# A change to a kernel

A Trainium2 kernel in raw Bass. Each change is traced through the code before it is run; then its result is given, and at the end why.

## The inputs

From the reference program:

~~~python
kernel_name = 'mk_gnn_preln_d4_gnn_r8_5c3e33'
~~~

The reference program's inputs, by name, type and shape:

~~~text
x: float32 [12500, 64]
src: int32 [212500]
dst: int32 [212500]
edge_type_65: int32 [212500]
edge_weight: float32 [212500]
edge_weight_n2: float32 [212500]
L0_gnn_W: float32 [2, 65, 64, 64]
L0_gnn_root: float32 [2, 64, 64]
L0_gnn_bias: float32 [2, 64]
L0_gnn_res_W: float32 [2, 64, 64]
L0_gnn_res_b: float32 [2, 64]
L1_gnn_W: float32 [64, 64]
L1_gnn_b: float32 [64]
L1_gnn_deg_coeff: float32 [2]
L1_gnn_coeff_param: float32 [3]
L1_gnn_scale_param: float32 [1]
L2_gnn_W: float32 [64]
L2_gnn_a: float32 [128]
L3_gnn_W: float32 [64, 64]
L3_gnn_b: float32 [64]
~~~

## The kernel

This version passes the check below. Parts that the changes do not touch are left out, as marked.

~~~python
from contextlib import ExitStack
import concourse.bass as bass
from concourse import mybir
ALU = mybir.AluOpType
ACT = mybir.ActivationFunctionType
AX = mybir.AxisListType
F32 = mybir.dt.float32
BF16 = mybir.dt.bfloat16
I32 = mybir.dt.int32
U16 = mybir.dt.uint16
ENG = mybir.EngineType
P = 128
D = 64
N = 12500
NB = -(-N // P)
NLAST = N - (NB - 1) * P
E = 212500
# ... lines 18 to 23 stand in the diff
NT = -(-E // P)
TC = -(-TT // P)
WIDE = D + 4
BESIDE_COUNT = 42
SC = 25
LN_EPS = 1e-5
class Count:
    def __init__(self):
        self.now = 0
    def up(self, by=1):
        self.now += by
        return by
def cast_rows(ap, n):
    return ap.broadcast_to([n, ap.shape[1]])
class Signals:
# ... lines 39 to 42 left out
    def new(self, name):
        self.held.append(self.nc.alloc_semaphore(name))
        return self.held[-1]
# ... lines 46 to 49 left out
signals = Signals()
class Step:
    def __init__(self, g, slot, half):
        self.g, self.slot, self.half = g, slot, half
# ... lines 54 to 59 left out
    def first(self):
        return isinstance(self.g, int) and self.g == 0
# ... lines 62 to 81 left out
def wait_positive(eng, sem, value):
    if isinstance(value, int) and value <= 0:
        return
    eng.wait_ge(sem, value)
def load_blocks(nc, engine, row, g, width=WIDE):
    _, values = nc.values_load_multi_w_load_instructions(
        row[:, bass.ds(g * G, G)], engines=[engine], min_val=0, max_val=(NB - 1) * width,
        skip_runtime_bounds_check_because="the row is clipped to the last block when it is made")
    return values
def edge_pass(nc, name, kind, c, rec, f_index, f_local, acc, aw, table=None, tw=0,
              own=None, ow=0, own_row=None, acc_row=None, beside=None):
# ... lines 93 to 101 left out
        def sb(n, shape, dt=F32):
            return ctx.enter_context(nc.sbuf_tensor(f"{name}_{n}", shape, dt))
# ... lines 104 to 108 left out
        sums = [ps(f"sums{s}", [P, banks, 512]) for s in range(2)]
# ... lines 110 to 161 left out
                def _(pool):
                    beside["pool"](pool)
# ... lines 164 to 290 left out
                        dve.tensor_scalar(small[:, 4, :], small[:, 3, :], 0.0, c["coeff"][:, 0:1], ALU.max, ALU.mult).then_inc(weighed, 1)
                        dve.tensor_scalar(small[:, 5, :], small[:, 3, :], 0.0, c["coeff"][:, 1:2], ALU.min, ALU.mult).then_inc(weighed, 1)
# ... lines 293 to 333 left out
    halves = (slice(0, NB // 2), slice(NB // 2, NB))
    with ExitStack() as ctx:
        stat = ctx.enter_context(nc.sbuf_tensor(f"{name}_stat", [P, 3, NB], F32))
        done = signals.new(f"{name}_done")
# ... lines 338 to 343 left out
            def _(act):
                for k, half in enumerate(halves):
                    act.wait_ge(done, 3 + k)
                    nc.scalar.activation(tmp[:, half, 0:D], h[:, half, :], ACT.Square).then_inc(squared, 1)
                act.wait_ge(done, 7)
                nc.scalar.activation(stat[:, 1, :], stat[:, 1, :], ACT.Sqrt).then_inc(rooted, 1)
# ... lines 350 to 368 left out
def times_weights(nc, name, c, h, w2, f, consume, k):
    pairs = NB // 2
    with ExitStack() as ctx:
# ... lines 372 to 376 left out
        copied, turned, turned_out, product, used, copy_turn = (
            signals.new(f"{name}_{n}") for n in names)
        with nc.Block() as block:
            @block.scalar
            def _(act):
# ... lines 382 to 386 left out
                def step(s):
# ... lines 388 to 390 left out
                    nc.scalar.copy(ht[s.slot][:, :], tp[s.slot][:, 0:P]).then_inc(turned_out, 1)
                over_pairs(act, step)
            @block.tensor
            def _(pe):
                def step(s):
                    pe.wait_ge(copied, s.g + 1)
# ... lines 397 to 399 left out
                    wait_positive(pe, used, (s.g - 1) * k)
# ... lines 401 to 406 left out
            def _(dve):
                def step(s):
# ... lines 409 to 446 stand in the diff
        "turned": signals.new(f"{name}_turned"),
        "fed": signals.new(f"{name}_fed"),
# ... lines 449 to 451 left out
    buf = [ctx.enter_context(nc.sbuf_tensor(f"{name}_buf{s}", [P, 2, YW], F32))[:, :, :] for s in range(YB - 2)]
    buf += [spare[:, k * 2 * YW:(k + 1) * 2 * YW].rearrange("p (b w) -> p b w", b=2) for k in range(2)]
    tp = ctx.enter_context(nc.psum_tensor(f"{name}_tp", [P, 2, 2, P], BF16))
    out = [ctx.enter_context(nc.psum_tensor(f"{name}_out{s}", [P, 2, 512], F32)) for s in range(2)]
    turned_out = signals.new(f"{name}_turned_out")
# ... lines 457 to 465 stand in the diff
        def transposes(s):
# ... lines 467 to 472 left out
        def step(s):
            if not s.last(1, pairs):
                transposes(s.next())
# ... lines 476 to 484 stand in the diff
                    mm = pe.matmul(o, other, w13[:, at], start=False, stop=True)
# ... lines 486 to 488 left out
    def act_program(act, feed=None):
        def turn_out(s):
            act.wait_ge(turned, s.g + 1)
            wait_positive(act, product, (s.g - 1) * YC)
            nc.scalar.copy(ht[s.slot][:, :, :, :], tp[:, :, :, :]).then_inc(turned_out, 1)
        def step(s):
# ... lines 495 to 498 left out
            for q in range(YC):
# ... lines 500 to 506 stand in the diff
        turn_out(Step(0, 0, 0))
        over_pairs(act, step)
    def sp_program(sp):
        def step(s):
# ... lines 511 to 525 stand in the diff
                    a, b = half * (NB // 2), (half + 1) * (NB // 2)
                    sp.dma_start(table.rearrange("(b p) d -> p b d", p=P)[:, a:b, :], tile[:, a:b, :]).then_inc(stored, 16)
                sp.wait_ge(stored, 32)
def make_records(nc, c, src, dst, etype, ew, ew2, deg_coeff, rec_a, rec_b, key_a, key_b, falls, scratch):
    with ExitStack() as ctx:
        def sb(n, shape, dt=F32):
            return ctx.enter_context(nc.sbuf_tensor(f"rec_{n}", shape, dt))
        def sem(n):
            return signals.new(f"rec_{n}")
        s_i, d_i, t_i = (scratch[0:EP, k * EC:(k + 1) * EC].bitcast(I32) for k in range(3))
        n_i = sb("whole", [EP, EC], I32)
        w1, w2 = sb("w1", [EP, EC]), sb("w2", [EP, EC])
        dc = sb("dc", [P, 2])
        neg = sb("neg", [EP, EC])
        after = sb("after", [EP, 1], I32)
        loaded, done, exps = sem("loaded"), sem("done"), sem("exps")
        ra, rb = rec_a[0:EP, 0:EC, :], rec_b[0:EP, 0:EC, :]
        n = Count()
        with nc.Block() as block:
            @block.sync
            def _(sp):
                for to, of in ((s_i, src), (d_i, dst), (t_i, etype), (w1, ew), (w2, ew2)):
                    sp.dma_start(to[:, :], of.rearrange("(p c) -> p c", c=EC)).then_inc(loaded, 16)
                sp.dma_start(dc[:, :], cast_rows(deg_coeff.rearrange("(a d) -> a d", a=1), P)).then_inc(loaded, 16)
                with nc.allow_non_contiguous_dma(reason="one value of each partition, once"):
                    sp.dma_start(after[0:EP - 1, :], dst.rearrange("(p c) -> p c", c=EC)[1:EP, 0:1]).then_inc(loaded, 16)
            @block.vector
            def _(dve):
# ... lines 554 to 556 left out
                dve.wait_ge(loaded, 112)
# ... lines 558 to 560 left out
                done_all()
                dve.tensor_tensor(neg[:, :], neg[:, :], w2[:, :], ALU.min).then_inc(done, n.up())
# ... lines 563 to 569 stand in the diff
                done_all()
                dve.tensor_reduce(falls[:, 0:1], rb[:, 0:EC - 1, 3], AX.X, ALU.add).then_inc(done, n.up())
# ... lines 572 to 576 left out
                dve.tensor_single_scalar(n_i[:, :], s_i[:, :], P - 1, ALU.bitwise_and).then_inc(done, n.up())
# ... lines 578 to 581 left out
                dve.tensor_single_scalar(n_i[:, :], s_i[:, :], 7, ALU.logical_shift_right).then_inc(done, n.up())
                done_all()
                dve.tensor_copy(key_b[:, :], n_i[:, :]).then_inc(done, n.up())
                dve.tensor_tensor(rb[:, :, 3], s_i[:, :], d_i[:, :], ALU.not_equal).then_inc(done, n.up())
# ... lines 586 to 594 left out
            def _(act):
                act.wait_ge(done, 4)
                nc.scalar.activation(neg[:, :], neg[:, :], ACT.Exp).then_inc(exps, 1)
                act.wait_ge(exps, 1)
                nc.scalar.activation(neg[:, :], neg[:, :], ACT.Ln, bias=1.0).then_inc(exps, 1)
class Chain:
    def __init__(self, name):
        self.sem, self.now = signals.new(name), 0
    def wait(self, eng):
        wait_positive(eng, self.sem, self.now)
    def up(self, by=1):
        self.now += by
        return by
def count_blocks(dve, c, t, key, k):
    before = k.now
# ... lines 610 to 619 left out
    before = k.now
# ... lines 621 to 639 left out
        dve.tensor_scalar(t["after"][0:NB, :], t["iota_t"][0:NB, q * QT:(q + 1) * QT], t["end_col"][0:NB, :], None,
                          ALU.is_ge).then_inc(compared, 1)
# ... lines 642 to 653 left out
        def sb(n, shape, dt=F32):
            return ctx.enter_context(nc.sbuf_tensor(f"begin_{n}", shape, dt))
        whole, last_i = sb("whole", [P, NB], I32), sb("last_i", [P, NB], I32)
        first, last, ends, some = (sb(n, [P, NB]) for n in ("first", "last", "ends", "some"))
# ... lines 658 to 662 left out
        stored, counted, prefixed, compared, tiled, chose, found, iotas = (
            signals.new(f"begin_{n}") for n in
            ("stored", "counted", "prefixed", "compared", "tiled", "chose", "found", "iotas"))
        with nc.Block() as block:
            @block.sync
            def _(sp):
                tail = (NT + 1) * P - E
                sp.dma_start(lin[0:E, :].rearrange("(p c) f -> p (c f)", c=EC),
                             rec_a[0:EP, 0:EC, :].rearrange("p c f -> p (c f)")).then_inc(stored, 16)
                sp.dma_start(lin[E:(NT + 1) * P, :].rearrange("(p r) f -> p (r f)", r=2), pad[0:tail // 2, 0:8]).then_inc(stored, 16)
                sp.wait_ge(stored, 32)
            @block.gpsimd
            def _(pool):
                pool.iota(t["iota_t"], [[1, TC * P]], base=0, channel_multiplier=0,
                          allow_small_or_imprecise_dtypes=True).then_inc(iotas, 1)
                pool.iota(number[:, :], [[P, TC]], base=0, channel_multiplier=1,
                          allow_small_or_imprecise_dtypes=True).then_inc(iotas, 1)
# ... lines 680 to 692 left out
                dve.memset(t["ones_e"], 1.0).then_inc(k.sem, k.up())
# ... lines 694 to 738 left out
def order_a_by_scatter(nc, c, t, key_a, place, rec_a, lin, unsorted, before_row, start_row):
# ... lines 740 to 746 left out
    def places(dve):
        dve.tensor_tensor(t["base"][0:EP, :], start_row[0:EP, :], before_row[0:EP, :], ALU.add).then_inc(k.sem, k.up())
        k.wait(dve)
        dve.tensor_scalar(t["base"][0:EP, :], t["base"][0:EP, :], -1.0, None, ALU.add).then_inc(k.sem, k.up())
        k.wait(dve)
        find_places(dve, c, t, key_a, place, k, turn)
        k.wait(dve)
        dve.tensor_copy(t["whole"], place).then_inc(k.sem, k.up())
    with nc.Block() as block:
        @block.vector
        def _(dve):
            if_unsorted(dve, places)
    with ExitStack() as moving:
        act_s, pool_s = scatter_records(nc, moving, "move_a", rec_a, t["whole"], lin, 0, EC // SC)
        with nc.Block() as block:
            @block.scalar
            def _(act):
                if_unsorted(act, act_s)
            @block.gpsimd
            def _(pool):
                if_unsorted(pool, pool_s)
def read_items(nc, c, lin, item, rec_a, tiles_a, beta):
    K = TC * 4
    with ExitStack() as ctx:
        got = ctx.enter_context(nc.sbuf_tensor("items", [P, TC, P * 4], F32))
        tp = [ctx.enter_context(nc.psum_tensor(f"items_tp{s}", [P, 4, P], F32)) for s in range(2)]
        read = [signals.new(f"items_read{s}") for s in range(TC)]
        turned, taken, named = (signals.new(f"items_{n}") for n in ("turned", "taken", "named"))
        rows = lin.rearrange("(t e) f -> t (e f)", e=P)
        with nc.Block() as block:
            @block.gpsimd
            def _(pool):
                for q in range(TC):
                    pool.indirect_dma_start(got[:, q, :], None, rows,
                                            bass.IndirectOffsetOnAxis(ap=item[:, q:q + 1], axis=0)).then_inc(read[q], 16)
            @block.tensor
            def _(pe):
                for q in range(TC):
                    pe.wait_ge(read[q], 16)
                    wait_positive(pe, taken, q - 1)
                    fields = got[:, q, :].rearrange("p (e f) -> p e f", f=4)
                    for f in range(4):
                        mm = pe.transpose(tp[q % 2][:, f, :], fields[:, :, f], c["ident"][:, :])
                    mm.then_inc(turned, 1)
            @block.scalar
            def _(act):
                for q in range(TC):
                    act.wait_ge(turned, q + 1)
                    n = min(P, TT - q * P)
                    nc.scalar.copy(rec_a[:, q * P:q * P + n, :], tp[q % 2][:, :, 0:n].rearrange("p f t -> p t f")).then_inc(taken, 1)
            @block.vector
            def _(dve):
                dve.wait_ge(taken, TC)
                dve.scalar_tensor_tensor(out=rec_a[:, :, 2], in0=tiles_a[:, :], scalar=-float(P), in1=rec_a[:, :, 2],
                                         op0=ALU.mult, op1=ALU.add).then_inc(named, 1)
                dve.wait_ge(named, 1)
                dve.tensor_scalar(tiles_a[32:64, :], tiles_a[32:64, :], float(WIDE), None, ALU.mult).then_inc(named, 1)
def order_b_places(nc, block, dve_first, c, t, key, place, tiles_b, counts_ps, m):
    k = m["chain"]
    def dve_program(dve):
        dve_first(dve)
        count_blocks(dve, c, t, key, k)
        k.wait(dve)
        dve.sem_inc(m["counted"], 1)
        dve.wait_ge(m["prefixed"], 1)
        dve.tensor_scalar(t["tiles_i"][:, :], counts_ps[:, 1, 0:NB], float(P - 1), None, ALU.add).then_inc(k.sem, k.up())
        k.wait(dve)
        dve.tensor_single_scalar(t["tiles_i"][:, :], t["tiles_i"][:, :], 7, ALU.logical_shift_right).then_inc(k.sem, k.up())
        k.wait(dve)
        dve.tensor_copy(t["tiles"][:, :], t["tiles_i"][:, :]).then_inc(k.sem, k.up())
        k.wait(dve)
        dve.tensor_tensor_scan(t["ends"][:, :], c["ones"][:, 0:NB], t["tiles"][:, :], 0.0, ALU.mult, ALU.add).then_inc(k.sem, k.up())
        k.wait(dve)
        dve.tensor_tensor(t["base"][:, :], t["ends"][:, :], t["tiles"][:, :], ALU.subtract).then_inc(k.sem, k.up())
        k.wait(dve)
        dve.tensor_scalar(t["base"][:, :], t["base"][:, :], float(P), -1.0, ALU.mult, ALU.add).then_inc(k.sem, k.up())
        k.wait(dve)
        dve.tensor_tensor(t["base"][0:EP, :], t["base"][0:EP, :], counts_ps[0:EP, 0, 0:NB], ALU.add).then_inc(k.sem, k.up())
# ... lines 825 to 828 left out
        dve.tensor_copy(t["whole"], place).then_inc(k.sem, k.up())
        k.wait(dve)
        dve.tensor_single_scalar(place_i, t["whole"], P - 1, ALU.bitwise_and).then_inc(k.sem, k.up())
# ... lines 832 to 844 left out
    at = [ctx.enter_context(nc.sbuf_tensor(f"{name}_at{s}", [EP, SC], I32)) for s in range(2)]
# ... lines 846 to 849 left out
        copy = eng.copy if eng.engine == ENG.Activation else eng.tensor_copy
# ... lines 851 to 870 left out
    whole = ctx.enter_context(nc.sbuf_tensor(f"{name}_whole", [P, 2, D], F32))
    split, turn = signals.new(f"{name}_split"), signals.new(f"{name}_feed_turn")
    K = 6
# ... lines 874 to 900 left out
        width = pad.shape[1]
        rows = table.rearrange("(p t) f -> p (t f)", p=P)
        with nc.Block() as block:
            @block.sync
            def _(sp):
                for k in range(TT * 4 // width):
                    sp.dma_start(rows[:, k * width:(k + 1) * width], pad[:, :]).then_inc(filled, 16)
                sp.wait_ge(filled, TT * 4 // width * 16)
def load_order(nc, name, table, rec):
    with ExitStack() as ctx:
        loaded = signals.new(f"{name}_loaded")
        with nc.Block() as block:
            @block.sync
            def _(sp):
                sp.dma_start(rec[:, :, :].rearrange("p t f -> p (t f)"),
                             table.rearrange("(p t) f -> p (t f)", p=P)).then_inc(loaded, 16)
                sp.wait_ge(loaded, 16)
def in_a_row(nc, name, ops):
    with ExitStack() as ctx:
        done = signals.new(f"{name}_done")
        with nc.Block() as block:
            @block.vector
            def _(dve):
                for k, (who, op) in enumerate(ops):
                    if who == "v":
                        wait_positive(dve, done, k)
                        op().then_inc(done, 1)
            @block.scalar
            def _(act):
                for k, (who, op) in enumerate(ops):
                    if who == "a":
                        wait_positive(act, done, k)
                        op().then_inc(done, 1)
def gnn_kernel(nc, x, src, dst, edge_type_65, edge_weight, edge_weight_n2, L0_gnn_W, L0_gnn_root, L0_gnn_bias,
               L0_gnn_res_W, L0_gnn_res_b, L1_gnn_W, L1_gnn_b, L1_gnn_deg_coeff, L1_gnn_coeff_param,
# ... lines 936 to 942 stand in the diff
    with ExitStack() as ctx:
        def sb(n, shape, dt=F32):
            return ctx.enter_context(nc.sbuf_tensor(n, shape, dt))
        h = sb("h", [P, NB * D])
        rec_a = sb("rec_a", [P, TT, 4])
        rec_b = sb("rec_b", [P, TT, 4])
        acc = sb("acc", [P, NB * WIDE])
        tab = sb("tab", [P, NB * WIDE])
        tiles_a = sb("tiles_a", [P, TT], I32)
        tiles_b = sb("tiles_b", [P, TT], I32)
        c = {n: sb(n, [P, P]) for n in ("ident", "iota", "lower", "ones")}
        c["ident_b"] = sb("ident_b", [P, P], BF16)
# ... lines 955 to 961 stand in the diff
                   (("b_cos", D), ("w_att", D), ("a_att", 2 * D), ("b_out", D), ("cp", 3), ("sp", 1))}
        pad_a, pad_b = sb("pad_a", [P, 176]), sb("pad_b", [P, 176])
        acc3 = acc[:, :].rearrange("p (b w) -> p b w", w=WIDE)
        tab3 = tab[:, :].rearrange("p (b w) -> p b w", w=WIDE)
        h3 = h[:, :].rearrange("p (b d) -> p b d", d=D)
        with ExitStack() as inner:
            col = inner.enter_context(nc.sbuf_tensor("col", [P, 1], F32))
            loaded, made, cleared, iotas = (signals.new(n) for n in
                                            ("c_loaded", "c_made", "c_cleared", "c_iotas"))
            with nc.Block() as block:
                @block.gpsimd
                def _(pool):
                    pool.iota(c["iota"][:, :], [[1, P]], base=0, channel_multiplier=0,
                              allow_small_or_imprecise_dtypes=True).then_inc(iotas, 1)
                    pool.iota(col[:, :], [[1, 1]], base=0, channel_multiplier=1,
                              allow_small_or_imprecise_dtypes=True).then_inc(iotas, 1)
# ... lines 978 to 991 left out
                def _(sp):
                    n = Count()
                    def load(to, of):
                        sp.dma_start(to, of).then_inc(loaded, n.up(16))
                    sp.wait_ge(cleared, 1)
                    load(h3[:, 0:NB - 1, :], x[0:(NB - 1) * P, :].rearrange("(b p) d -> p b d", p=P))
# ... lines 998 to 1006 stand in the diff
                    for l in range(2):
                        load(biases[l][:, 0:D], cast_rows(L0_gnn_bias[l:l + 1, :], P))
# ... lines 1009 to 1012 left out
                    sp.wait_ge(loaded, n.now)
        cp, sc = rows_of["cp"], rows_of["sp"]
        in_a_row(nc, "coefficients", [
# ... lines 1016 to 1025 left out
            ("v", lambda: v.tensor_scalar(coeff[:, 6:7], sc[:, :], 0.0, None, ALU.max)),
            ("v", lambda: v.tensor_tensor(coeff[:, 3:4], coeff[:, 6:7], coeff[:, 7:8], ALU.add)),
# ... lines 1028 to 1054 stand in the diff
            "is_b": is_b, "ones_e": ones_e, "rank": acc[0:EP, 2 * EC:3 * EC],
            "whole": tab[0:EP, 0:EC].bitcast(I32), "whole2": tab[0:EP, EC:2 * EC].bitcast(I32),
# ... lines 1057 to 1063 stand in the diff
                                      ("base", [P, NB], F32), ("count", [EP, NB], F32), ("diag", [P, NB], F32),
                                      ("end_col", [P, 1], F32), ("after", [P, QT], F32)):
                    t[n_] = inner.enter_context(nc.sbuf_tensor(f"sort_{n_}", shape, dt))
                counts_ps = inner.enter_context(nc.psum_tensor("counts_ps", [P, 2, 512], F32))
                with ExitStack() as first:
                    falls = first.enter_context(nc.sbuf_tensor("falls", [EP, 2], F32))
                    unsorted = first.enter_context(nc.sbuf_tensor("unsorted", [P, 1], I32))
                    item = first.enter_context(nc.sbuf_tensor("item", [P, TC], I32))
                    before_row, start_row = (first.enter_context(nc.sbuf_tensor(n_, [P, NB], F32)) for n_ in ("before_row", "start_row"))
                    make_records(nc, c, src, dst, edge_type_65, edge_weight, edge_weight_n2, L1_gnn_deg_coeff,
                                 rec_a, rec_b, key_a, key_b, falls, tab)
                    order_a_begins(nc, c, t, key_a, falls, rec_a, lin_a, pad_a, tiles_a, item, unsorted, counts_ps,
                                   before_row, start_row)
                    order_a_by_scatter(nc, c, t, key_a, spare[0:EP, 0:EC], rec_a, lin_a, unsorted, before_row, start_row)
                    read_items(nc, c, lin_a, item, rec_a, tiles_a, None)
# ... lines 1079 to 1086 stand in the diff
                    m["chain"] = chain = Chain("sort_b_steps")
                    dve_b, pe_b = order_b_places(
                        nc, None, lambda dve: dve.memset(t["ones_e"], 1.0).then_inc(chain.sem, chain.up()),
                        c, t, key_b, place_b, tiles_b, counts_ps, m)
                    with nc.Block() as block:
                        @block.gpsimd
                        def _(pool):
                            pool_y(pool)
                        @block.sync
                        def _(sp):
                            sp_y(sp)
                        @block.scalar
                        def _(act):
                            act_y(act)
                        @block.tensor
                        def _(pe):
                            pe_b(pe, pe_y)
                        @block.vector
                        def _(dve):
                            dve_b(dve)
                signals.clear()
            with ExitStack() as moving:
                stage_s, pool_s = scatter_records(nc, moving, "move_b0", rec_b, place_b.bitcast(I32), order_b, 0, BESIDE_COUNT)
                edge_pass(nc, "count", "count", c, rec_a, 0, 2, acc, R, acc_row=tiles_a[32:33, :],
                          beside={"act": stage_s, "pool": pool_s})
            in_a_row(nc, "counts", [
                ("v", lambda: v.tensor_reduce(inv_deg[:, :], acc3[:, :, 0:R], AX.X, ALU.add)),
                ("v", lambda: v.tensor_scalar(s_src[:, :], inv_deg[:, :], 1.0, None, ALU.max)),
                ("a", lambda: a.activation(s_src[:, :], s_src[:, :], ACT.Sqrt)),
# ... lines 1116 to 1123 stand in the diff
            edge_pass(nc, "typed0", "typed", c, rec_a, 0, 2, acc, D, table=typed_table, tw=D, own=tab, ow=R,
                      own_row=row_a, acc_row=row_a)
# ... lines 1126 to 1144 stand in the diff
                feed_turn = signals.new("y1_feed_turn")
                def feed(act, s):
# ... lines 1147 to 1150 left out
                    for n_, of in enumerate((acc, tab)):
                        of = of[:, bass.ds(s.g * P, P)].bitcast(BF16).rearrange("p (b w) -> p b w", w=P)
                        ins = act.copy(pair[:, :, n_, :], of)
                    ins.then_inc(y["fed"], 1)
                with nc.Block() as block:
                    @block.sync
                    def _(sp):
                        sp_y(sp)
                    @block.scalar
                    def _(act):
                        act_y(act, feed)
                    @block.tensor
                    def _(pe):
                        pe_y(pe)
# ... lines 1165 to 1170 stand in the diff
        load_order(nc, "load_b", order_b, rec_b)
# ... lines 1172 to 1174 left out
        xt = sb("xt", [P, NB * D])
        x3 = xt[:, :].rearrange("p (b d) -> p b d", d=D)
        with ExitStack() as inner:
            cleared, loaded = (signals.new(n) for n in ("x_cleared", "x_loaded"))
            with nc.Block() as block:
                @block.vector
                def _(dve):
                    dve.memset(xt[:, (NB - 1) * D:NB * D], 0.0).then_inc(cleared, 1)
                @block.sync
                def _(sp):
                    sp.wait_ge(cleared, 1)
# ... lines 1186 to 1192 stand in the diff
            return ap.unsqueeze(2).broadcast_to([P, NB, n])
        signals.clear()
        normalize(nc, "norm1", x3, h3, acc3)
        with ExitStack() as inner:
            def consume(dve, s, res, used):
                to = tab[:, bass.ds(s.g * (2 * WIDE), 2 * WIDE)].rearrange("p (b w) -> p b w", w=WIDE)[:, :, 0:D]
                dve.tensor_tensor(to, res, rows_of["b_cos"][:, :].unsqueeze(1).broadcast_to([P, 2, D]), ALU.add).then_inc(used, 1)
# ... lines 1200 to 1206 left out
        store_table(nc, "cos_table", tab3, node_table, WIDE)
# ... lines 1208 to 1217 stand in the diff
        in_a_row(nc, "att_begin", [
# ... lines 1219 to 1228 left out
        in_a_row(nc, "att_end", [
            ("v", lambda: v.tensor_scalar(acc3[:, :, D], acc3[:, :, D], 1e-37, None, ALU.max)),
            ("v", lambda: v.reciprocal(s_src[:, :], acc3[:, :, D])),
# ... lines 1232 to 1239 stand in the diff
        normalize(nc, "norm3", x3, h3, acc3)
# ... lines 1241 to 1265 stand in the diff
            with nc.Block() as block:
                @block.sync
                def _(sp):
                    sp.dma_start(out[0:(NB - 1) * P, :].rearrange("(b p) d -> p b d", p=P), x3[:, 0:NB - 1, :]).then_inc(stored, 16)
                    sp.dma_start(out[(NB - 1) * P:N, :], x3[0:NLAST, NB - 1, :]).then_inc(stored, 16)
                    sp.wait_ge(stored, 32)
# ... lines 1272 to 1289 left out
~~~

## The check

Each version is built for the chip and then run in the instruction-level simulator with its race detector on. The run must end, and the outputs must be finite and agree with the reference within bounds. A version can fail by a data race, a semaphore race, a deadlock, NaN or inf, wrong values, a read of memory that it has not written, or a refusal by the build. The simulator fills memory that was never written with NaN and refuses most reads of bytes that still belong to an earlier tile.

## Change 1, to the kernel above

~~~diff
--- before.py
+++ after.py
@@ -18,6 +18,7 @@
 EP = 125
 EC = E // EP
 R = 65
+RT = R + 2
 G = 8
 NG = -(-((E + NB * (P - 1)) // P) // (2 * G)) * 2
 TT = NG * G
@@ -409,38 +410,52 @@
                     dve.wait_ge(product, s.g + 1)
                     consume(dve, s, out[s.slot][:, :, 0:f], used)
                 over_pairs(dve, step)
-YW = 416
-YC = R * D // YW
+YW = 7 * D
+YC = -(-RT * D // YW)
 YB = 4
-assert YW * YC == R * D and YC % 2 == 0 and 2 * YC % YB == 0
-def split_weights(nc, name, w, parts):
-    HT = -(-R // 2)
+assert YC % 2 == 0 and 2 * YC % YB == 0
+def split_weights(nc, name, w, root, res, parts, first=None):
+    HT = -(-RT // 4)
     with ExitStack() as ctx:
-        tile = ctx.enter_context(nc.sbuf_tensor(f"{name}_whole", [P, HT * D], F32))
-        loaded, done = signals.new(f"{name}_loaded"), signals.new(f"{name}_done")
+        tile = [ctx.enter_context(nc.sbuf_tensor(f"{name}_whole{s}", [P, HT * D], F32)) for s in range(2)]
+        loaded = [signals.new(f"{name}_loaded{s}") for s in range(2)]
+        done, copied = signals.new(f"{name}_done"), signals.new(f"{name}_copied")
         w11, w22, w13 = parts
-        halves = ((0, HT), (HT, R))
+        pieces = [(k, k % 2, k * HT, min((k + 1) * HT, RT)) for k in range(4)]
+        assert pieces[3][2] < R
+        K = 4
         with nc.Block() as block:
             @block.sync
             def _(sp):
-                for k, (a, b) in enumerate(halves):
-                    wait_positive(sp, done, 5 * k)
+                for k, s, a, b in pieces:
+                    if k >= 2:
+                        sp.wait_ge(done, K * (k - 1))
+                    types = min(b, R) - a
                     for to in (0, D):
-                        sp.dma_start(tile[to:to + D, 0:(b - a) * D].rearrange("k (r o) -> k r o", r=b - a),
-                                     w[a:b].rearrange("r k o -> k r o")).then_inc(loaded, 16)
+                        sp.dma_start(tile[s][to:to + D, 0:types * D].rearrange("k (r o) -> k r o", r=types),
+                                     w[a:a + types].rearrange("r k o -> k r o")).then_inc(loaded[s], 16)
+                        if b == RT:
+                            sp.dma_start(tile[s][to:to + D, types * D:(types + 1) * D], root).then_inc(loaded[s], 16)
+                            sp.dma_start(tile[s][to:to + D, (types + 1) * D:(types + 2) * D], res).then_inc(loaded[s], 16)
+            @block.scalar
+            def _(act):
+                for k, s, a, b in pieces:
+                    act.wait_ge(done, K * k + 1)
+                    nc.scalar.copy(w13[0:D, a * D:b * D], w11[0:D, a * D:b * D]).then_inc(copied, 1)
             @block.vector
             def _(dve):
-                for k, (a, b) in enumerate(halves):
-                    at, of = slice(a * D, b * D), slice(0, (b - a) * D)
-                    dve.wait_ge(loaded, 32 * (k + 1))
-                    dve.tensor_copy(w11[:, at], tile[:, of]).then_inc(done, 1)
-                    dve.wait_ge(done, 5 * k + 1)
-                    dve.tensor_copy(w13[0:D, at], w11[0:D, at]).then_inc(done, 1)
-                    dve.tensor_tensor(tile[:, of], tile[:, of], w11[:, at], ALU.subtract).then_inc(done, 1)
-                    dve.wait_ge(done, 5 * k + 3)
-                    dve.tensor_copy(w22[:, at], tile[:, of]).then_inc(done, 1)
-                    dve.wait_ge(done, 5 * k + 4)
-                    dve.tensor_tensor(w13[D:P, at], tile[D:P, of], w22[D:P, at], ALU.subtract).then_inc(done, 1)
+                if first is not None:
+                    first(dve)
+                for k, s, a, b in pieces:
+                    at, whole = slice(a * D, b * D), tile[s][:, 0:(b - a) * D]
+                    dve.wait_ge(loaded[s], 32 * (k // 2 + 1) + (64 if b == RT else 0))
+                    dve.tensor_copy(w11[:, at], whole).then_inc(done, 1)
+                    dve.wait_ge(done, K * k + 1)
+                    dve.tensor_tensor(whole, whole, w11[:, at], ALU.subtract).then_inc(done, 1)
+                    dve.wait_ge(done, K * k + 2)
+                    dve.tensor_copy(w22[:, at], whole).then_inc(done, 1)
+                    dve.wait_ge(done, K * k + 3)
+                    dve.tensor_tensor(w13[D:P, at], whole[D:P, :], w22[D:P, at], ALU.subtract).then_inc(done, 1)
 def typed_rows(nc, ctx, name, c, parts, table, spare):
     y = {
         "pair": [ctx.enter_context(nc.sbuf_tensor(f"{name}_pair{s}", [P, 2, 2, P], BF16)) for s in range(2)],
@@ -457,9 +472,11 @@
     product = signals.new(f"{name}_product")
     taken = signals.new(f"{name}_taken")
     stored = [signals.new(f"{name}_stored{s}") for s in range(YB)]
-    dram = table.rearrange("(b p r) d -> p b (r d)", p=P, r=R)
+    dram = table.rearrange("(b p r) d -> p b (r d)", p=P, r=RT)
     pairs = NB // 2
     w11, w22, w13 = parts
+    def columns(q):
+        return slice(q * YW, min((q + 1) * YW, RT * D))
     def buffer_of(s, q):
         return (s.slot * YC + q) % YB, (s.slot * YC + q) // YB
     def pe_program(pe):
@@ -476,9 +493,9 @@
             pe.wait_ge(turned_out, s.g + 1)
             for q in range(YC):
                 wait_positive(pe, taken, s.g * YC + (q - 1))
-                at = slice(q * YW, (q + 1) * YW)
+                at = columns(q)
                 for j in range(2):
-                    o = out[q % 2][:, j, 0:YW]
+                    o = out[q % 2][:, j, 0:at.stop - at.start]
                     first, other = ht[s.slot][:, j, 0, :], ht[s.slot][:, j, 1, :]
                     pe.matmul(o, first, w11[:, at], start=True, stop=False)
                     pe.matmul(o, first, w22[:, at], start=False, stop=False)
@@ -500,7 +517,8 @@
                 b, uses = buffer_of(s, q)
                 wait_positive(act, stored[b], s.half * (16 * (2 * YC // YB)) + 16 * uses)
                 act.wait_ge(product, s.g * YC + (q + 1))
-                nc.scalar.copy(buf[b], out[q % 2][:, :, 0:YW]).then_inc(taken, 1)
+                w = columns(q).stop - columns(q).start
+                nc.scalar.copy(buf[b][:, :, 0:w], out[q % 2][:, :, 0:w]).then_inc(taken, 1)
         if feed is not None:
             feed(act, Step(0, 0, 0))
             feed(act, Step(1, 1, 0))
@@ -511,15 +529,20 @@
             for q in range(YC):
                 b, _ = buffer_of(s, q)
                 sp.wait_ge(taken, s.g * YC + (q + 1))
-                sp.dma_start(dram[:, bass.ds(s.g * 2, 2), q * YW:(q + 1) * YW], buf[b]).then_inc(stored[b], 16)
+                at = columns(q)
+                sp.dma_start(dram[:, bass.ds(s.g * 2, 2), at], buf[b][:, :, 0:at.stop - at.start]).then_inc(stored[b], 16)
         over_pairs(sp, step)
         for b in range(YB):
             sp.wait_ge(stored[b], 16 * -(-(pairs * YC - b) // YB))
     return y, pe_program, act_program, sp_program
-def store_table(nc, name, tile, table, width):
+def store_table(nc, name, tile, table, width, beside=None):
     with ExitStack() as ctx:
         stored = signals.new(f"{name}_stored")
         with nc.Block() as block:
+            if beside is not None:
+                @block.vector
+                def _(dve):
+                    beside()
             @block.sync
             def _(sp):
                 for half in range(2):
@@ -563,7 +586,7 @@
                 dve.tensor_copy(ra[:, :, 1], s_i[:, :]).then_inc(done, n.up())
                 dve.tensor_copy(ra[:, :, 2], d_i[:, :]).then_inc(done, n.up())
                 dve.tensor_copy(ra[:, :, 3], t_i[:, :]).then_inc(done, n.up())
-                dve.scalar_tensor_tensor(out=ra[:, :, 0], in0=s_i[:, :], scalar=float(R), in1=t_i[:, :],
+                dve.scalar_tensor_tensor(out=ra[:, :, 0], in0=s_i[:, :], scalar=float(RT), in1=t_i[:, :],
                                          op0=ALU.mult, op1=ALU.add).then_inc(done, n.up())
                 dve.tensor_tensor(rb[:, 0:EC - 1, 3], d_i[:, 0:EC - 1], d_i[:, 1:EC], ALU.is_gt).then_inc(done, n.up())
                 dve.tensor_tensor(falls[0:EP - 1, 1:2], d_i[0:EP - 1, EC - 1:EC], after[0:EP - 1, :], ALU.is_gt).then_inc(done, n.up())
@@ -936,7 +959,7 @@
                L1_gnn_scale_param, L2_gnn_W, L2_gnn_a, L3_gnn_W, L3_gnn_b, out):
     signals.start(nc)
     v, a = nc.vector, nc.scalar
-    typed_table = nc.dram_tensor("typed_table", [NB * P * R, D], F32).ap()
+    typed_table = nc.dram_tensor("typed_table", [NB * P * RT, D], F32).ap()
     node_table = nc.dram_tensor("node_table", [NB * P, WIDE], F32).ap()
     lin_a = nc.dram_tensor("lin_a", [(NT + 1) * P, 4], F32).ap()
     order_b = nc.dram_tensor("order_b", [P * TT, 4], F32).ap()
@@ -955,7 +978,6 @@
         c["coeff"] = coeff = sb("coeff", [P, 8])
         s_src = sb("s_src", [P, NB])
         inv_deg = sb("inv_deg", [P, NB])
-        root_res = [sb(f"root_res{l}", [P, 2 * D]) for l in range(2)]
         biases = [sb(f"biases{l}", [P, 2 * D]) for l in range(2)]
         w_cos, w_out = sb("w_cos", [P, D]), sb("w_out", [P, D])
         rows_of = {n: sb(n, [P, k]) for n, k in
@@ -998,9 +1020,6 @@
                     load(h3[0:NLAST, NB - 1, :], x[(NB - 1) * P:N, :])
                     for half in range(2):
                         at = slice(half * D, half * D + D)
-                        for l in range(2):
-                            load(root_res[l][at, 0:D], L0_gnn_root[l])
-                            load(root_res[l][at, D:2 * D], L0_gnn_res_W[l])
                         load(w_cos[at, :], L1_gnn_W)
                         with nc.allow_non_contiguous_dma(reason="a small transposed weight, once"):
                             load(w_out[at, :], L3_gnn_W.rearrange("o k -> k o"))
@@ -1028,27 +1047,45 @@
         ])
         normalize(nc, "norm0", h3, h3, acc3)
         def relational_end(l, x_tile=None):
+            BP = -(-NB // 4)
+            pieces = [(k, k % 2, slice(k * BP, min((k + 1) * BP, NB))) for k in range(4)]
+            K = 3 if x_tile is None else 4
             with ExitStack() as inner:
-                part = [inner.enter_context(nc.sbuf_tensor(f"part{l}_{s}", [P, 2, 2 * D], F32)) for s in range(2)]
-                K = 5 if x_tile is not None else 4
-                def consume(dve, s, res, used):
-                    b = part[s.slot]
-                    dve.tensor_tensor(b[:, :, :], res, biases[l][:, :].unsqueeze(1).broadcast_to([P, 2, 2 * D]),
-                                      ALU.add).then_inc(used, 1)
-                    dve.wait_ge(used, s.g * K + 1)
-                    sums = acc[:, bass.ds(s.g * (2 * WIDE), 2 * WIDE)].rearrange("p (b w) -> p b w", w=WIDE)[:, :, 0:D]
-                    dve.tensor_tensor(b[:, :, 0:D], b[:, :, 0:D], sums, ALU.add).then_inc(used, 1)
-                    dve.wait_ge(used, s.g * K + 2)
-                    dve.tensor_scalar(b[:, :, :], b[:, :, :], 0.0, None, ALU.max).then_inc(used, 1)
-                    dve.wait_ge(used, s.g * K + 3)
-                    to = (h if x_tile is None else x_tile)[:, bass.ds(s.g * (2 * D), 2 * D)].rearrange("p (b d) -> p b d", d=D)
-                    if x_tile is None:
-                        dve.tensor_tensor(to, b[:, :, 0:D], b[:, :, D:2 * D], ALU.add).then_inc(used, 1)
-                    else:
-                        dve.tensor_tensor(to, to, b[:, :, 0:D], ALU.add).then_inc(used, 1)
-                        dve.wait_ge(used, s.g * K + 4)
-                        dve.tensor_tensor(to, to, b[:, :, D:2 * D], ALU.add).then_inc(used, 1)
-                times_weights(nc, f"rel{l}", c, h, root_res[l], 2 * D, consume, K)
+                part = [inner.enter_context(nc.sbuf_tensor(f"part{l}_{s}", [P, BP, 2 * D], F32)) for s in range(2)]
+                loaded = [signals.new(f"rel{l}_loaded{s}") for s in range(2)]
+                done, cut = signals.new(f"rel{l}_done"), signals.new(f"rel{l}_cut")
+                products = typed_table.rearrange("(b p r) d -> p b (r d)", p=P, r=RT)
+                with nc.Block() as block:
+                    @block.sync
+                    def _(sp):
+                        for k, s, at in pieces:
+                            if k >= 2:
+                                sp.wait_ge(done, K * (k - 1))
+                            sp.dma_start(part[s][:, 0:at.stop - at.start, :], products[:, at, R * D:RT * D]).then_inc(loaded[s], 16)
+                    @block.scalar
+                    def _(act):
+                        for k, s, at in pieces:
+                            act.wait_ge(done, K * k + 1)
+                            res = part[s][:, 0:at.stop - at.start, D:2 * D]
+                            nc.scalar.activation(res, res, ACT.Relu).then_inc(cut, 1)
+                    @block.vector
+                    def _(dve):
+                        for k, s, at in pieces:
+                            n = at.stop - at.start
+                            both = part[s][:, 0:n, :]
+                            root, res = both[:, :, 0:D], both[:, :, D:2 * D]
+                            dve.wait_ge(loaded[s], 16 * (k // 2 + 1))
+                            dve.tensor_tensor(both, both, biases[l][:, :].unsqueeze(1).broadcast_to([P, n, 2 * D]),
+                                              ALU.add).then_inc(done, 1)
+                            dve.wait_ge(done, K * k + 1)
+                            dve.tensor_tensor(root, root, acc3[:, at, 0:D], ALU.add).then_inc(done, 1)
+                            dve.wait_ge(done, K * k + 2)
+                            dve.wait_ge(cut, k + 1)
+                            dve.scalar_tensor_tensor(out=h3[:, at, :] if x_tile is None else root, in0=root, scalar=0.0, in1=res,
+                                                     op0=ALU.max, op1=ALU.add).then_inc(done, 1)
+                            if x_tile is not None:
+                                dve.wait_ge(done, K * k + 3)
+                                dve.tensor_tensor(x_tile[:, at, :], x_tile[:, at, :], root, ALU.add).then_inc(done, 1)
         accb = acc[0:EP, :].bitcast(BF16)
         key_a, key_b, is_b, ones_e = (accb[:, k * EC:(k + 1) * EC] for k in range(4))
         t = {
@@ -1057,7 +1094,7 @@
             "iota_t": tab[:, 2 * EC:2 * EC + TC * P],
         }
         with ExitStack() as sort:
-            spare = sort.enter_context(nc.sbuf_tensor("spare", [P, TT], F32))
+            spare = sort.enter_context(nc.sbuf_tensor("spare", [P, max(TT, 4 * YW)], F32))
             place_b = sort.enter_context(nc.sbuf_tensor("place_b", [EP, EC], F32))[:, :]
             with ExitStack() as inner:
                 for n_, shape, dt in (("tiles_i", [P, NB], I32), ("tiles", [P, NB], F32), ("ends", [P, NB], F32),
@@ -1079,8 +1116,8 @@
                 fill_order(nc, "order_b", order_b, pad_b)
                 signals.clear()
                 with ExitStack() as first:
-                    parts = [first.enter_context(nc.sbuf_tensor(f"y0_{n_}", [P, R * D], BF16)) for n_ in ("w11", "w22", "w13")]
-                    split_weights(nc, "w0", L0_gnn_W[0], parts)
+                    parts = [first.enter_context(nc.sbuf_tensor(f"y0_{n_}", [P, RT * D], BF16)) for n_ in ("w11", "w22", "w13")]
+                    split_weights(nc, "w0", L0_gnn_W[0], L0_gnn_root[0], L0_gnn_res_W[0], parts)
                     y, pe_y, act_y, sp_y = typed_rows(nc, first, "y0", c, parts, typed_table, spare=spare)
                     pool_y = feed_by_pool(nc, first, "y0", h, y)
                     m = {n_: signals.new(f"sort_b_{n_}") for n_ in ("counted", "prefixed", "compared", "tiled", "turn")}
@@ -1116,8 +1153,7 @@
                 ("v", lambda: v.tensor_scalar(inv_deg[:, :], inv_deg[:, :], 0.0, None, ALU.is_gt)),
                 ("v", lambda: v.reciprocal(s_src[:, :], s_src[:, :])),
                 ("v", lambda: v.tensor_tensor(inv_deg[:, :], inv_deg[:, :], s_src[:, :], ALU.mult)),
-                ("v", lambda: v.memset(tab[:, :], 0.0)),
-                ("v", lambda: v.tensor_scalar(acc3[:, :, 0:R], acc3[:, :, 0:R], 1.0, None, ALU.max)),
+                    ("v", lambda: v.tensor_scalar(acc3[:, :, 0:R], acc3[:, :, 0:R], 1.0, None, ALU.max)),
                 ("v", lambda: v.reciprocal(tab3[:, :, 0:R], acc3[:, :, 0:R])),
             ])
             row_a, row_b = tiles_a[32:33, :], tiles_b[32:33, :]
@@ -1126,19 +1162,18 @@
             relational_end(0)
             signals.clear()
             h12, h31 = (v_[:, 0:NB * D].bitcast(BF16).rearrange("p (b w) -> p b w", w=P) for v_ in (acc, tab))
-            in_a_row(nc, "split", [
-                ("v", lambda: v.tensor_copy(h12[:, :, 0:D], h3)),
-                ("v", lambda: v.tensor_tensor(h3, h3, h12[:, :, 0:D], ALU.subtract)),
-                ("v", lambda: v.tensor_copy(h12[:, :, D:P], h3)),
-                ("v", lambda: v.tensor_tensor(h3, h3, h12[:, :, D:P], ALU.subtract)),
-                ("v", lambda: v.tensor_copy(h31[:, :, 0:D], h3)),
-                ("v", lambda: v.tensor_copy(h31[:, :, D:P], h12[:, :, 0:D])),
-                ("v", lambda: v.tensor_tensor(h3, h3, h12[:, :, D:P], ALU.add)),
-                ("v", lambda: v.tensor_tensor(h3, h3, h12[:, :, 0:D], ALU.add)),
-            ])
+            split = Chain("split_steps")
+            def split_h(dve):
+                for op in (lambda: v.tensor_copy(h12[:, :, 0:D], h3),
+                           lambda: v.tensor_tensor(h3, h3, h12[:, :, 0:D], ALU.subtract),
+                           lambda: v.tensor_copy(h12[:, :, D:P], h3),
+                           lambda: v.tensor_tensor(h31[:, :, 0:D], h3, h12[:, :, D:P], ALU.subtract),
+                           lambda: v.tensor_copy(h31[:, :, D:P], h12[:, :, 0:D])):
+                    split.wait(dve)
+                    op().then_inc(split.sem, split.up())
             with ExitStack() as second:
-                parts = [second.enter_context(nc.sbuf_tensor(f"y1_{n_}", [P, R * D], BF16)) for n_ in ("w11", "w22", "w13")]
-                split_weights(nc, "w1", L0_gnn_W[1], parts)
+                parts = [second.enter_context(nc.sbuf_tensor(f"y1_{n_}", [P, RT * D], BF16)) for n_ in ("w11", "w22", "w13")]
+                split_weights(nc, "w1", L0_gnn_W[1], L0_gnn_root[1], L0_gnn_res_W[1], parts, first=split_h)
                 y, pe_y, act_y, sp_y = typed_rows(nc, second, "y1", c, parts, typed_table, spare=spare)
                 stage_s, pool_s = scatter_records(nc, second, "move_b1", rec_b, place_b.bitcast(I32), order_b,
                                                   BESIDE_COUNT, EC // SC - BESIDE_COUNT)
@@ -1165,6 +1200,8 @@
                     @block.vector
                     def _(dve):
                         stage_s(dve)
+                        split.wait(dve)
+                        dve.tensor_tensor(h3, h3, h12[:, :, 0:D], ALU.add).then_inc(split.sem, split.up())
                     @block.gpsimd
                     def _(pool):
                         pool_s(pool)
@@ -1186,7 +1223,7 @@
                     sp.dma_start(x3[:, 0:NB - 1, :], x[0:(NB - 1) * P, :].rearrange("(b p) d -> p b d", p=P)).then_inc(loaded, 16)
                     sp.dma_start(x3[0:NLAST, NB - 1, :], x[(NB - 1) * P:N, :]).then_inc(loaded, 16)
                     sp.wait_ge(loaded, 32)
-        relational_end(1, xt)
+        relational_end(1, x3)
         def rows(ap, n):
             return ap.unsqueeze(1).broadcast_to([P, NB, n])
         def cols(ap, n):
@@ -1208,10 +1245,10 @@
         edge_pass(nc, "cosine", "cosine", c, rec_b, 0, 1, acc, D, table=node_table, tw=WIDE, own=tab, ow=R,
                   own_row=row_b, acc_row=row_b)
         in_a_row(nc, "cos_end", [
-            ("v", lambda: v.tensor_scalar(tab3[:, :, 0:D], tab3[:, :, 0:D], coeff[:, 2:3], None, ALU.mult)),
-            ("v", lambda: v.tensor_tensor(acc3[:, :, 0:D], acc3[:, :, 0:D], tab3[:, :, 0:D], ALU.add)),
-            ("v", lambda: v.tensor_scalar(acc3[:, :, 0:D], acc3[:, :, 0:D], coeff[:, 3:4], None, ALU.mult)),
-            ("v", lambda: v.tensor_tensor(x3, x3, acc3[:, :, 0:D], ALU.add)),
+            ("v", lambda: v.scalar_tensor_tensor(out=acc3[:, :, 0:D], in0=tab3[:, :, 0:D], scalar=coeff[:, 2:3],
+                                                 in1=acc3[:, :, 0:D], op0=ALU.mult, op1=ALU.add)),
+            ("v", lambda: v.scalar_tensor_tensor(out=x3, in0=acc3[:, :, 0:D], scalar=coeff[:, 3:4], in1=x3,
+                                                 op0=ALU.mult, op1=ALU.add)),
         ])
         signals.clear()
         normalize(nc, "norm2", x3, h3, acc3)
@@ -1232,8 +1269,8 @@
             ("v", lambda: v.tensor_tensor(acc3[:, :, 0:D], acc3[:, :, 0:D], cols(s_src[:, :], D), ALU.mult)),
             ("v", lambda: v.tensor_scalar(h3, acc3[:, :, 0:D], 0.0, None, ALU.min)),
             ("a", lambda: a.activation(h3, h3, ACT.Exp)),
-            ("v", lambda: v.tensor_scalar(h3, h3, -1.0, None, ALU.add)),
-            ("v", lambda: v.scalar_tensor_tensor(out=h3, in0=acc3[:, :, 0:D], scalar=0.0, in1=h3, op0=ALU.max, op1=ALU.add)),
+            ("v", lambda: v.tensor_scalar(acc3[:, :, 0:D], acc3[:, :, 0:D], 0.0, None, ALU.max)),
+            ("v", lambda: v.scalar_tensor_tensor(out=h3, in0=h3, scalar=-1.0, in1=acc3[:, :, 0:D], op0=ALU.add, op1=ALU.add)),
             ("v", lambda: v.tensor_tensor(x3, x3, h3, ALU.add)),
         ])
         signals.clear()
@@ -1241,25 +1278,24 @@
         in_a_row(nc, "prop_begin", [
             ("v", lambda: v.tensor_tensor(tab3[:, :, 0:D], h3, cols(inv_deg[:, :], D), ALU.mult)),
         ])
-        store_table(nc, "prop_table", tab3, node_table, WIDE)
+        store_table(nc, "prop_table", tab3, node_table, WIDE,
+                    beside=lambda: v.tensor_tensor(x3, x3, rows(rows_of["b_out"][:, :], D), ALU.add))
         edge_pass(nc, "prop0", "plain", c, rec_a, 1, 2, acc, D, table=node_table, tw=WIDE, acc_row=row_a)
         signals.clear()
         in_a_row(nc, "prop_mid", [
             ("v", lambda: v.tensor_tensor(acc3[:, :, 0:D], acc3[:, :, 0:D], cols(inv_deg[:, :], D), ALU.mult)),
-            ("v", lambda: v.tensor_tensor(h3, h3, acc3[:, :, 0:D], ALU.add)),
             ("v", lambda: v.tensor_tensor(tab3[:, :, 0:D], acc3[:, :, 0:D], cols(inv_deg[:, :], D), ALU.mult)),
         ])
-        store_table(nc, "prop_table2", tab3, node_table, WIDE)
+        store_table(nc, "prop_table2", tab3, node_table, WIDE,
+                    beside=lambda: v.tensor_tensor(h3, h3, acc3[:, :, 0:D], ALU.add))
         edge_pass(nc, "prop1", "plain", c, rec_a, 1, 2, acc, D, table=node_table, tw=WIDE, acc_row=row_a)
         in_a_row(nc, "prop_end", [
             ("v", lambda: v.tensor_tensor(acc3[:, :, 0:D], acc3[:, :, 0:D], cols(inv_deg[:, :], D), ALU.mult)),
             ("v", lambda: v.tensor_tensor(h3, h3, acc3[:, :, 0:D], ALU.add)),
-            ("v", lambda: v.tensor_scalar(h3, h3, 0.3, None, ALU.mult)),
-            ("v", lambda: v.tensor_tensor(x3, x3, rows(rows_of["b_out"][:, :], D), ALU.add)),
         ])
         def consume(dve, s, res, used):
             to = xt[:, bass.ds(s.g * (2 * D), 2 * D)].rearrange("p (b d) -> p b d", d=D)
-            dve.tensor_tensor(to, to, res, ALU.add).then_inc(used, 1)
+            dve.scalar_tensor_tensor(out=to, in0=res, scalar=0.3, in1=to, op0=ALU.mult, op1=ALU.add).then_inc(used, 1)
         times_weights(nc, "prop", c, h, w_out, D, consume, 1)
         with ExitStack() as inner:
             stored = signals.new("out_stored")
~~~

### Trace

1. Hunks in order.
- `RT = R + 2` = 67 rows per node in `typed_table`.
- `YW` 416 to 448, `YC` still 10; `split_weights` takes four pieces, two tiles, `loaded[s]`, `done`, `copied`, and a scalar copy.
- `typed_rows`: `columns(q)`, narrower last chunk, in `out`, `buf`, DRAM.
- `store_table` gains `beside` on the vector engine.
- `make_records` index uses `RT`; the table grows; `root_res` and its loads go.
- `relational_end` reads products from DRAM into `part`, with `loaded`, `done`, `cut`.
- `spare` widens; `parts` widen to `RT * D`.
- "counts" loses `v.memset(tab[:, :], 0.0)`.
- "split" moves into `split_h`, with one last add in the y1 block.
- "cos_end", "att_end", "prop_*" are fused or moved; 0.3 moves into `consume`.

2. Constants. NB = 98, EC = 1700, E + 98*127 = 224946, so 1758 tiles, NG = 220, TT = 1760, TC = 14. RT*D = 4288. `YC` = ceil(4288/448) = 10, even, and 20 % 4 = 0, so the assertion holds. Chunk 0 is 0:448, chunk 5 is 2240:2688, chunk 9 is 4032:4288, width 256. A chunk of 448 fp32 is 1792 bytes, inside a 2 KiB bank. `spare` needs 4*448 = 1792 columns and `max(TT, 4 * YW)` gives that.

3. `split_weights`. HT = 17; pieces are 0:17, 17:34, 34:51, 51:67. For the last, `types` = 14, root sits at type 14, res at 15; 16 types are copied, all written. `loaded[0]` reaches 32, then 64. `loaded[1]` reaches 32, then 32+32+64 = 128, and the wait is 32*2 + 64 = 128. Could increments of piece 3 meet the wait of piece 1? They are issued after `done` 8, which is the end of piece 1. Piece 2 waits for `done` 4, the end of piece 0. No mixing.

4. The scalar copy of piece k waits for `done` 4k+1, which is the `w11` copy. It writes `w13[0:D]`; the vector engine writes `w13[D:P]`. Disjoint partitions. Nothing waits on `copied`, but the consumer is in a later Block, as with other final increments such as `named`. The vector subtraction waits for 4k+1, the `w22` copy for 4k+2, the last for 4k+3. Each read-after-write has its wait, which the Trainium skill (VectorE, on DRAIN) requires.

5. `typed_rows` buffers. Slot 0 uses buffers (0+q)%4, slot 1 (10+q)%4, five uses each over twenty. Per double step `16 * (2 * YC // YB)` = 80. With 49 pairs, 490 chunks: ends are 16*ceil((490-b)/4) = 123*16 for b = 0, 1 and 122*16 for b = 2, 3. These match the stores. Each chunk width is used alike by the matmul, copy and DMA.

6. Index and table. `s*67 + t` is at most about 837500, below 2^24, so exact in fp32. The table is written for all 98 blocks with `r=RT`.

7. `relational_end`. BP = 25; pieces 25, 25, 25, 23. For layer 0, K = 3: piece 2 loads after `done` 3, piece 3 after 6. The third increment of each piece follows `cut` k+1, so the relu on the same slot has ended. With K = 4 the fourth increment follows the last read of `root`. `loaded[s]` waits are 16, 16, 32, 32. The relu touches D:2D while the vector engine adds into 0:D, so no overlap. `3k+1` orders the bias add before both. The values are relu(root + sum) + relu(res), as before. `xt` becomes `x3`, which `x_tile[:, at, :]` needs.

8. Space in layer 1. Printed lasting tensors: h 25088, records 56320, acc and tab 53312, tile rows 14080, squares 2304, coeff 32, `s_src` and `inv_deg` 784, biases 1024, weights 512, rows 1296, pads 1408; total 156160. Adding xt 25088 and `part` 25600 gives 206848, below about 208 KiB. In the y0 scope growth is 768+128+512-1024 = 384 bytes; its total needs `QT`, whose line is left out.

9. `split_h`. h becomes h-h1 at the second op; the fourth no longer writes `h3` but writes `h31` low half as (h-h1)-h2. The added vector op in the y1 block makes `h3` = (h-h1)+h1 = h. It waits on `split`, and the scalar feed only reads acc and tab there. Closed.

10. The "counts" row. After the change tab is written by `v.reciprocal(tab3[:, :, 0:R], ...)`, columns 0:65 of each 68. Who writes columns 65:68? Earlier uses: `make_records` scratch to 3*1700 = 5100 on 125 partitions, `iota_t` from 3400 to 3400+1792 = 5192. Later `h31` covers `tab[:, 0:NB * D]`, 0:6272. tab has 98*68 = 6664 columns. Block 92 starts at 6256, so its columns 65:68 are 6321:6324; block 97 ends at 6664. Blocks 92 to 97 keep three columns each that no printed line writes.

11. Does anything read them? For `typed0`, `ow=R` names 65 columns, written. Then `consume` for the cosine weights writes `[:, :, 0:D]` only. `store_table(nc, "cos_table", tab3, node_table, WIDE)` issues `tile[:, a:b, :]`, all 68 columns; its second half is blocks 49 to 98. So it reads tab 6321:6324 and the five following triples. The deleted memset had supplied those zeros. `edge_pass` with `tw=WIDE` also names the full row of `node_table`. Lines 1200 to 1206 stand between and are left out; a write of 65:68 there is not shown.

12. Remaining places. "cos_end": tab*c2+acc, then acc*c3+x; same values. "att_end": exp(min)-1 plus max; the rectification follows the min in the serial chain. `beside` touches x3, or h3 and acc3, while the DMA reads tab3; disjoint, and the next users are in later Blocks. The 0.3 scales the product while `b_out` is added to x3 unscaled, as before. `scalar_tensor_tensor` with one PSUM input is within the rule of one PSUM tensor input.

13. Weighing. The semaphore arithmetic closes everywhere. The one open fault is the removed memset: the cosine table store reads never-written columns of blocks 92 to 97 on every schedule. The forecast is a read of unwritten memory at `cos_table`. The doubt is whether left-out lines fill those columns.

Verdict before the run: it reads memory that it has not written, or goes out of bounds (chance of passing: 24 in 100).

### Result

The version read memory that it had not written, or went out of bounds.

~~~text
RuntimeError: Attempt to read data for sbuf tensor tab (id: 10) accessed memory that's partially uninitialized
~~~

## Trying a fix

Steps 10 and 11 found it: the message's `tab` (id 10 is its tensor number) lacks columns 65:68 in blocks 92 to 97 once the "counts" memset is gone. The message does not name the reader, so `cos_table` is only a likely one. Those columns need zeros before every later reader.

~~~diff
--- before.py
+++ after.py
@@ -1154,5 +1154,6 @@
                 ("v", lambda: v.reciprocal(s_src[:, :], s_src[:, :])),
                 ("v", lambda: v.tensor_tensor(inv_deg[:, :], inv_deg[:, :], s_src[:, :], ALU.mult)),
-                    ("v", lambda: v.tensor_scalar(acc3[:, :, 0:R], acc3[:, :, 0:R], 1.0, None, ALU.max)),
+                ("v", lambda: v.memset(tab3[:, :, R:WIDE], 0.0)),
+                ("v", lambda: v.tensor_scalar(acc3[:, :, 0:R], acc3[:, :, 0:R], 1.0, None, ALU.max)),
                 ("v", lambda: v.reciprocal(tab3[:, :, 0:R], acc3[:, :, 0:R])),
             ])
~~~

The memset fills columns 65:68 of all 98 blocks and the reciprocal fills 0:65, so all 6664 columns are written before `typed0`, whichever later line read them. `in_a_row` orders the new entry by its own count, and no space is added. The remaining risk is a second fault in the rewritten `relational_end`, `split_h` or `beside` code, which the early stop may have hidden; their printed waits close. Chance of passing: 85 in 100.

The patched version passed the check.

The run confirms that the unwritten padding of `tab` was the fault and that nothing behind it fails this check; it does not name the reader, and the patched version was not run on a chip. The patch cures the read and gives up one narrow part of the change. "blocks 92 to 97" holds only after `h31`. At `typed0` the printed writes leave the padding of block 76 onward unwritten too, and on partitions 125 to 127, which the `[0:EP]` scratch does not reach, also that of blocks 0 to 49. `beside` has no wait that could close; it rests on operands disjoint from the store's and on the separate Blocks.

## Why change 1 failed

The rule comes from the stated check: a version can fail by a read of memory that it has not written. Before the change, `v.memset(tab[:, :], 0.0)` protected every later full-width read of `tab`.

Whether a chip would give wrong results is unclear. `h31` overwrites the padding of blocks 0 to 91 in the passing version too, which suggests that its value is not used after that point, but `edge_pass` is largely left out. If no result uses the padding, the patch changes nothing in the outputs of a chip and only removes the read that the check refuses.

The trace in hindsight. The forecast was right. Step 10 decided it by listing the writers of the padding, and step 11 found a full-width store. One number in step 2 is false: the code floors 224946 / 128 to 1757 tiles, not 1758; NG = 220 and TT = 1760 follow all the same. Step 11 rested on left-out lines for "`ow=R` names 65 columns" and for what stands between the weights and the store; it said so only of the latter. The failing run and the passing patch together show that left-out lines do not fill all of the padding before its first read, but not that `cos_table` is that read. The patched version passed with the rest of the change in place, which agrees with the closings of steps 3 to 7, 9 and 12 without testing any of them alone.

To carry over. When a whole-tile memset is dropped because later writes seem to cover the tile, compare the partitions, columns and blocks written by then with what each later read takes; the printed table store, for one, takes the padding columns too.
